# A change to a kernel

A Trainium2 kernel in Tile. Each change is traced through the code before it is run; then its result is given, and at the end why.

## The inputs

From the reference program:

~~~python
kernel_name = 'mk_seq_preln_d2_jaxref_r8_3889a9'
~~~

The reference program's inputs, by name, type and shape:

~~~text
L0_attn_x: float32 [4, 512, 256]
L0_attn_w_project: float32 [768, 256]
L0_attn_w_out: float32 [256, 256]
L0_ffn_router_w: float32 [2048, 256]
L0_ffn_router_b: float32 [2048]
L0_ffn_expert_w: float32 [8, 256, 256]
L0_ffn_expert_b: float32 [8, 256]
L1_attn_w_qkv: float32 [3072, 256]
L1_attn_w_proj: float32 [256, 2048]
L1_ffn_gate_W_packed: int32 [2048, 128]
L1_ffn_gate_scales: float32 [2048, 8]
L1_ffn_up_W_packed: int32 [2048, 128]
L1_ffn_up_scales: float32 [2048, 8]
L1_ffn_down_W_packed: int32 [256, 1024]
L1_ffn_down_scales: float32 [256, 64]
~~~

## The kernel

This version passes the check below. Parts that the changes do not touch are left out, as marked.

~~~python
from contextlib import ExitStack
import concourse.bass as bass
import concourse.tile as tile
from concourse import mybir
from concourse._compat import with_exitstack
from concourse.masks import make_identity
F32 = mybir.dt.float32
BF16 = mybir.dt.bfloat16
I32 = mybir.dt.int32
AF = mybir.ActivationFunctionType
ALU = mybir.AluOpType
AX = mybir.AxisListType
PSUM = bass.MemoryType.PSUM
P = 128
HID = 256
NS, NB = 4, 512
NT = 16
NC = 4
NBLK = 4
EPS = 1e-5
NEG = -1.0e30
NH0 = 16
NE = 8
NKV, HPK = 4, 4
# ... lines 25 to 27 left out
def tile_transformer(
# ... lines 29 to 34 left out
    bias: bass.AP,
# ... lines 36 to 45 left out
):
    nc = tc.nc
    const = ctx.enter_context(tc.tile_pool(name="const", bufs=1))
    xres = const.tile([P, NT, HID], F32, name="xres")
    def load_x(j):
        nc.sync.dma_start(
            out=xres[:, 4 * j : 4 * j + 4, :], in_=x[:, 4 * j : 4 * j + 4, :]
# ... lines 53 to 56 left out
    eps_t = const.tile([P, 1], F32, name="eps_t")
    nc.vector.memset(eps_t, EPS)
    half_t = const.tile([P, 1], F32, name="half_t")
    nc.vector.memset(half_t, 0.5)
    mask32 = const.tile([P, 32], F32, name="mask32")
    nc.vector.tensor_reduce(
        mask32, ident.rearrange("p (t b) -> p b t", b=32), AX.X, ALU.add
    )
    fold8 = const.tile([P, 8], F32, name="fold8")
    nc.vector.tensor_reduce(
        fold8, ident.rearrange("p (t b) -> p b t", b=8), AX.X, ALU.add
    )
    mask8 = const.tile([P, NS, 8], F32, name="mask8")
    nc.vector.tensor_copy(mask8, fold8.unsqueeze(1).to_broadcast([P, NS, 8]))
    dn = ctx.enter_context(ExitStack())
    ps_dn = dn.enter_context(tc.tile_pool(name="dn", bufs=2, space=PSUM))
    w_ffn0 = ctx.enter_context(ExitStack())
    wa = w_ffn0.enter_context(tc.tile_pool(name="w_ffn0", bufs=1, side="right"))
    rw = wa.tile([P, 2, NE, HID], F32, name="rw")
    ew = wa.tile([P, 2, NE, HID], F32, name="ew")
    bp = wa.tile([P, 512], BF16, name="bp")
# ... lines 78 to 94 stand in the diff
                dst = dst.rearrange("p (two k) -> p two k", two=2)
# ... lines 96 to 102 stand in the diff
            nc.tensor.transpose(ps[:, t, :], xn[:, t, hc * P : (hc + 1) * P], ident)
        return ps
    def normed_T(j, pool, small, ps_pool, tag, deinterleave=False, out_pool=None):
        xn = layernorm(j, pool, small, deinterleave)
        xT = (out_pool or pool).tile([P, 2, 512], F32, tag="xT", name=f"xT{j}")
        for hc in range(2):
            ps = transposed(xn, hc, ps_pool, tag, f"xT_ps{j}_{hc}")
            nc.scalar.copy(xT[:, hc, :], ps.rearrange("p t q -> p (t q)"))
        return xT
    def add_residual(g, ps):
        nc.vector.tensor_tensor(xres[:, g, :], xres[:, g, :], ps, ALU.add)
    xTs = {}
    def dense(ps, g, w, pair, bias_at):
        nc.tensor.matmul(
            ps, lhsT=sel[:, bias_at + pair, :], rhs=bp, start=True, stop=False
        )
        xT = xTs[g // 4]
        for hc in range(2):
            nc.tensor.matmul(
                ps, lhsT=xT[:, hc, (g % 4) * P : (g % 4 + 1) * P],
# ... lines 123 to 214 stand in the diff
        a2 = l0.enter_context(tc.tile_pool(name="l0_2", bufs=2))
        a3 = l0.enter_context(tc.tile_pool(name="l0_3", bufs=3))
        ps_sc = l0.enter_context(tc.tile_pool(name="l0_sc", bufs=5, space=PSUM))
        ps_mm = l0.enter_context(tc.tile_pool(name="l0_mm", bufs=1, space=PSUM))
        wp = w0.tile([P, 2, 768], F32, name="wp")
        for hc in range(2):
            eng = nc.sync if hc else nc.scalar
            eng.dma_start(out=wp[:, hc, :], in_=w_project[hc * P : (hc + 1) * P, :])
        wo = w0.tile([P, 2, HID], F32, name="wo")
        shift_row = mask32[:, 0:1]
        qk = w0.tile([P, 4, NBLK + 2, NS, P], F32, name="qk")
        maxes = [w0.tile([P, 4, 4, 32], F32, name=f"mx{i}") for i in range(2)]
        va = w0.tile([P, NBLK * NS * NH0 * 17 + 15], F32, name="va")
        per_block = NS * NH0 * 17
        def blank(j):
            eng = nc.vector if not j else nc.gpsimd
            eng.tensor_copy(
                qk[:, :, j].rearrange("p g s q -> p g (s q)"),
                shift_row.unsqueeze(1).to_broadcast([P, 4, 512]),
            )
            to = va.shape[1] if j == NBLK - 1 else (j + 1) * per_block
            eng.memset(va[:, j * per_block : to], 1.0)
        blank(0)
        for i in range(2):
            nc.gpsimd.memset(qk[:, :, NBLK + i].rearrange("p g s q -> p g (s q)"), 0.0)
            nc.gpsimd.memset(maxes[i], 0.0)
        ident_h = w0.tile([P, P], BF16, name="ident_h")
        nc.gpsimd.tensor_copy(ident_h, ident)
        later = w0.tile([P, P], BF16, name="later")
        nc.gpsimd.memset(later, 0.0)
        nc.gpsimd.affine_select(
            out=later, in_=later, compare_op=ALU.is_ge, fill=NEG,
            base=0, pattern=[[-1, P]], channel_multiplier=1,
        )
# ... lines 249 to 255 stand in the diff
                nc.sync.dma_start(out=bs[32 * i : 32 * i + 8, :], in_=bias)
            nc.gpsimd.tensor_copy(bh, bs)
            nc.gpsimd.tensor_copy(bp[0:32], bh[0:32])
            nc.gpsimd.tensor_tensor(br, bs, bh, ALU.subtract)
            nc.gpsimd.tensor_copy(bh, br)
            nc.gpsimd.tensor_copy(bp[32:64], bh[32:64])
            nc.gpsimd.tensor_tensor(br, br, bh, ALU.subtract)
            nc.gpsimd.tensor_copy(bp[64:96], br[64:96])
            for i in range(8):
                nc.gpsimd.tensor_copy(sel[:, i, :], mask32[:, i : i + 1].to_broadcast([P, P]))
        def load_pair(w, dram, n):
            hc, e = divmod(n, 4)
            tc.keep_in_program_order(
                nc.sync.dma_start(
                    out=w[:, hc, 2 * e : 2 * e + 2],
                    in_=dram[hc * P : (hc + 1) * P, 2 * e : 2 * e + 2],
                )
            )
        def project(j, xT, half, stage, i):
            at = 256 * (1 - i) + 128 * half
            ps = ps_dn.tile([P, 512], F32, tag="dn", name=f"qk_ps{j}_{half}_{i}")
            for hc in range(2):
                nc.tensor.matmul(
                    ps, lhsT=wp[:, hc, at : at + P],
                    rhs=xT[:, hc].rearrange("p s q -> p (s q)"), start=hc == 0, stop=hc == 1,
                )
            nc.scalar.copy(stage[:, i], ps)
            if i:
                to = 4 + j % 2
                for r in range(8):
                    h = 32 * (r % 4)
                    eng = nc.scalar if j == 0 and r % 2 else nc.sync
                    eng.dma_start(
                        out=qk[h + 1 : h + 17, 2 * half + r // 4, j : to + 1 : to - j].rearrange(
                            "p i s q -> p i (s q)"
                        ),
                        in_=stage[16 * r : 16 * r + 16],
                    )
        def values(j, xT, s):
            ps = ps_dn.tile([P, 2, HID], F32, tag="dn", name=f"v_ps{j}_{s}")
            for i in range(2):
                for hc in range(2):
                    nc.tensor.matmul(
                        ps[:, i], lhsT=xT[:, hc, s + i], rhs=wp[:, hc, 512:768],
                        start=hc == 0, stop=hc == 1,
                    )
            at = j * per_block
            to = va[:, at : at + per_block].rearrange("p (s h d) -> p s h d", s=NS, d=17)
            nc.scalar.copy(
# ... lines 305 to 330 stand in the diff
            n = (4, 2, 1, 1)[j]
            for s in range(NS):
                batches += [(j, s, range(g, g + n)) for g in range(0, 4, n)]
        NBT = len(batches)
        open_scores = {}
        def queries(j, g):
            return qk[:, g, 4 + j % 2]
        def greatest(n):
            j, s, gs = batches[n]
            nk = (j + 1) * P
            tiles = [ps_sc.tile([P, 512], F32, tag="sc", name=f"s1_{n}_{h}") for h in range(4)]
            for b, g in enumerate(gs):
# ... lines 343 to 350 left out
        def mask(n):
            j, s, gs = batches[n]
            nk, nb = (j + 1) * P, len(gs)
            tiles = open_scores.pop(n)
# ... lines 355 to 366 left out
        def shift(n):
            j, s, gs = batches[n]
            ps = ps_mm.tile([P, 4, P], F32, tag="mm", name=f"mxT_{n}")
# ... lines 370 to 375 left out
            nc.vector.tensor_tensor(q, q, ps[:, :nb], ALU.subtract)
        powers_of = {}
        def powers(n):
            j, s, gs = batches[n]
            nk, nb = (j + 1) * P, len(gs)
            tiles = [ps_sc.tile([P, 512], F32, tag="sc", name=f"s2_{n}_{h}") for h in range(4)]
            for b, g in enumerate(gs):
                for c in range(j + 1):
                    at = b * nk + c * P
                    for h in range(4):
                        r = slice(32 * h, 32 * h + 32)
                        nc.tensor.matmul(
                            tiles[h][:, at : at + P],
                            lhsT=qk[r, g, c, s, :], rhs=queries(j, g)[r, s],
                            start=True, stop=True,
                        )
            powers_of[n] = []
            for pair in range(2):
                pt = a3.tile([P, 2, 512], F32, tag="pt", name=f"pt_{n}_{pair}")
                for i in range(2):
                    nc.scalar.activation(
                        pt[:, i, : nb * nk], tiles[2 * pair + i][:, : nb * nk], AF.Exp, scale=0.25
                    )
                last = pt[:, :, : nb * nk].rearrange("p h (b k) -> p h b k", b=nb)[
                    :, :, :, j * P :
                ]
                pattern = [[0, 2], [0, nb], [1, P]]
                if nb == 1:
                    last, pattern = last[:, :, 0], [[0, 2], [1, P]]
                nc.gpsimd.affine_select(
                    out=last, in_=last, compare_op=ALU.is_ge, fill=0.0,
                    base=0, pattern=pattern, channel_multiplier=-1,
                )
                powers_of[n].append(pt)
        avs_of = {}
# ... lines 411 to 417 stand in the diff
                        at = c * per_block + (s * NH0 + 4 * g + r) * 17
                        of = (b * (j + 1) + c) * P
                        nc.tensor.matmul(
                            av[32 * r : 32 * r + 32, b], lhsT=va[:, at : at + 32],
                            rhs=powers_of[n][r // 2][:, r % 2, of : of + P],
                            start=b == 0 and c == 0, stop=b == nb - 1 and c == j,
                        )
            del powers_of[n]
            if gs[0] == 0:
                avs_of[j, s] = a2.tile([P, 4, P], F32, tag="avs", name=f"avs_{j}_{s}")
# ... lines 428 to 433 stand in the diff
                nc.tensor.transpose(
# ... lines 435 to 446 stand in the diff
            for k in range(2):
                nc.tensor.transpose(
# ... lines 449 to 459 stand in the diff
                        nc.tensor.matmul(
                            ps[:, i],
                            lhsT=aTs[j][:, k, 4 * (t + i) : 4 * (t + i) + 4].rearrange(
                                "p g s b -> p (g s b)"
# ... lines 464 to 474 stand in the diff
        nc.sync.dma_start(out=wo, in_=w_out.rearrange("(k p) o -> p k o", p=P))
# ... lines 476 to 520 stand in the diff
                load_pair(w, dram, 2 * n % 8 + 1)
            if n == 0:
                biases()
            if n in (3, 7):
                blank((n + 1) // 4 + 1)
# ... lines 526 to 535 stand in the diff
        sc = pool.tile(shape, F32, tag="dq_s", name=f"dq_s{n}")
        nc.sync.dma_start(out=wi, in_=packed)
        for b in range(8):
            nc.sync.dma_start(out=sc[16 * b : 16 * b + 16], in_=scales(b))
        for half, dst in enumerate((low, high)):
            mi = pool.tile(shape, I32, tag="dq_m", name=f"dq_m{n}_{half}")
            si = pool.tile(shape, I32, tag="dq_i", name=f"dq_i{n}_{half}")
            a = pool.tile(shape, F32, tag="dq_a", name=f"dq_a{n}_{half}")
            b_ = pool.tile(shape, F32, tag="dq_b", name=f"dq_b{n}_{half}")
            if half:
                nc.vector.tensor_scalar(
                    mi, wi, 4, 7, ALU.logical_shift_right, ALU.bitwise_and
                )
                nc.vector.tensor_scalar(
                    si, wi, 4, 8, ALU.logical_shift_right, ALU.bitwise_and
# ... lines 551 to 554 left out
            nc.vector.scalar_tensor_tensor(a, mi, 4.0, mi, ALU.max, ALU.add)
            nc.vector.tensor_scalar(b_, mi, 6.0, 2.0, ALU.max, ALU.mult)
            nc.vector.scalar_tensor_tensor(a, a, -16.0, b_, ALU.add, ALU.add)
            nc.vector.tensor_scalar(b_, si, -0.125, 0.5, ALU.mult, ALU.add)
            nc.vector.tensor_tensor(a, a, b_, ALU.mult)
            nc.vector.tensor_tensor(dst, a, sc, ALU.mult)
    def dequant_in(pool, name, w, s, dst, q):
        dequant(
            pool, f"{name}{q}",
            w[:, q].rearrange("p a k -> p (a k)"),
            lambda b: s[b : b + 1, q * 256 : (q + 1) * 256].to_broadcast([16, 256]),
# ... lines 566 to 568 left out
    with ExitStack() as l1:
        wb = l1.enter_context(tc.tile_pool(name="w_l1", bufs=1))
        wqkv = wb.tile([P, 2, NKV, HPK + 2, P], F32, name="wqkv")
        for hc in range(2):
            nc.sync.dma_start(out=wqkv[:, hc], in_=w_qkv[hc * P : (hc + 1) * P])
        wpj = wb.tile([P, NKV * HPK, HID], F32, name="wpj")
        nc.sync.dma_start(out=wpj, in_=w_proj.rearrange("(e p) h -> p e h", p=P))
        c1 = l1.enter_context(tc.tile_pool(name="l1_1", bufs=1))
        c2 = l1.enter_context(tc.tile_pool(name="l1_2", bufs=2))
        ps_mm = l1.enter_context(tc.tile_pool(name="l1_mm", bufs=4, space=PSUM))
        ps_y = l1.enter_context(tc.tile_pool(name="l1_y", bufs=1, space=PSUM))
        seen = mask8.rearrange("p s b -> p (s b)").unsqueeze(1).to_broadcast([P, 16, 32])
        state = {}
        def start_block(j):
            xT = normed_T(j, c1, c1, ps_mm, "mm")
            v = c1.tile([P, 4, NKV, P], F32, tag="v", name=f"v{j}")
            for t in range(4):
                ps = ps_mm.tile([P, 512], F32, tag="mm", name=f"v1_ps{j}_{t}")
                for hc in range(2):
                    nc.tensor.matmul(
                        ps, lhsT=xT[:, hc, t * P : (t + 1) * P], rhs=wqkv[:, hc, :, HPK + 1, :],
                        start=hc == 0, stop=hc == 1,
                    )
                nc.scalar.copy(v[:, t].rearrange("p k d -> p (k d)"), ps)
            state[j] = xT, v, []
        def probs(j, kv):
            xT, _, _ = state[j]
            n = f"{j}_{kv}"
            qT = c1.tile([P, HPK, 512], F32, tag="qT", name=f"qT{n}")
            kT = c1.tile([P, 512], F32, tag="kT", name=f"kT1_{n}")
            for h in range(HPK + 1):
                ps = ps_mm.tile([P, 512], F32, tag="mm", name=f"qk1_ps{n}_{h}")
                for hc in range(2):
                    nc.tensor.matmul(
                        ps, lhsT=wqkv[:, hc, kv, h, :], rhs=xT[:, hc, :],
                        start=hc == 0, stop=hc == 1,
                    )
                nc.scalar.copy(kT if h == HPK else qT[:, h, :], ps)
            ps = ps_mm.tile([P, 4, HPK, 32], F32, tag="mm", name=f"s_{n}")
# ... lines 608 to 614 left out
            sm = c1.tile([P, 16, 32], F32, tag="sm", name=f"sm{n}")
# ... lines 616 to 618 left out
            nc.vector.tensor_tensor(sm, sm, seen, ALU.mult)
            sc = c2.tile([P, 16, 4], F32, tag="sc", name=f"sc{n}")
            nc.vector.tensor_reduce(
                sc.rearrange("p i s -> p (i s)"),
                sm.rearrange("p i (s b) -> p (i s) b", b=8), AX.X, ALU.add,
            )
            mx = c2.tile([P, 16], F32, tag="mx", name=f"mx1_{n}")
            sub = c2.tile([P, 16, 4], F32, tag="sub", name=f"sub{n}")
            ex = c2.tile([P, 16, 4], F32, tag="ex", name=f"ex{n}")
            pr = c2.tile([P, 16, 4], F32, tag="pr", name=f"pr{n}")
            nc.vector.tensor_reduce(mx, sc, AX.X, ALU.max)
            nc.vector.tensor_tensor(
                sub, sc, mx.unsqueeze(2).to_broadcast([P, 16, 4]), ALU.subtract
            )
            nc.scalar.activation(ex, sub, AF.Exp, scale=SCALE1)
            nc.vector.tensor_reduce(mx, ex, AX.X, ALU.add)
            nc.vector.reciprocal(mx, mx)
            nc.vector.tensor_tensor(
                pr, ex, mx.unsqueeze(2).to_broadcast([P, 16, 4]), ALU.mult
            )
            return pr
        def mix(j, kv, pr):
            _, v, ys = state[j]
            if not kv:
                for i in range(2):
                    ys.append(ps_y.tile([P, 2, HID], F32, tag=f"y{i}", name=f"o1_{j}_{i}"))
            n = f"{j}_{kv}"
            full = c1.tile([P, 16, NS, 8], F32, tag="full", name=f"full{n}")
            nc.vector.tensor_tensor(
                full.rearrange("p i s b -> p (i s) b"),
                pr.rearrange("p i s -> p (i s)").unsqueeze(2).to_broadcast([P, 64, 8]),
                fold8.unsqueeze(1).to_broadcast([P, 64, 8]), ALU.mult,
            )
            pT = c1.tile([P, 4, HPK, 32], F32, tag="pT", name=f"pT{n}")
# ... lines 653 to 655 left out
            avs = [
                ps_mm.tile([P, 4, HPK, 32], F32, tag="mm", name=f"a_{n}_{c}") for c in range(NC)
            ]
            for t in range(4):
                for c in range(NC):
                    r = slice(32 * c, 32 * c + 32)
                    nc.tensor.matmul(
                        avs[c][:, t], lhsT=v[r, t, kv, :], rhs=pT[r, t], start=True, stop=True
                    )
            oT = c2.tile([P, HPK, 512], F32, tag="oT", name=f"oT{n}")
            oq = oT.rearrange("p h (t c q) -> p c t h q", c=NC, q=32)
            for c in range(NC):
                nc.scalar.copy(oq[:, c], avs[c])
            last = kv == NKV - 1
            for t in range(4):
                for h in range(HPK):
                    nc.tensor.matmul(
                        ys[t // 2][:, t % 2], lhsT=oT[:, h, t * P : (t + 1) * P],
                        rhs=wpj[:, HPK * kv + h, :],
                        start=kv == 0 and h == 0 and t % 2 == 0,
                        stop=last and h == HPK - 1 and t % 2 == 1,
                    )
                if last and t % 2:
                    both = xres[:, 4 * j + t - 1 : 4 * j + t + 1, :]
                    nc.vector.tensor_tensor(both, both, ys[t // 2], ALU.add)
        pending = None
        def attention_part(j, kv):
            nonlocal pending
            if kv == 0:
                if pending is not None:
                    mix(*pending)
                    pending = None
                start_block(j)
            pr = probs(j, kv)
# ... lines 690 to 704 stand in the diff
        wu = wc.tile([P, 2, NJ, 2, P], F32, name="wu")
# ... lines 706 to 712 stand in the diff
        mix(*pending)
    dn.close()
    with ExitStack() as f1:
        wd_p = f1.enter_context(tc.tile_pool(name="f1_w", bufs=1))
        d2 = f1.enter_context(tc.tile_pool(name="f1_2", bufs=2))
        d3 = f1.enter_context(tc.tile_pool(name="f1_3", bufs=3))
        ps_gu = f1.enter_context(tc.tile_pool(name="f1_gu", bufs=2, space=PSUM))
        ps_x = f1.enter_context(tc.tile_pool(name="f1_x", bufs=2, space=PSUM))
        ps_o = f1.enter_context(tc.tile_pool(name="f1_o", bufs=2, space=PSUM))
        wd = wd_p.tile([P, NJ, 2, HID], F32, name="wd")
        def inner(j):
            xT = normed_T(j, d2, d2, ps_x, "x", deinterleave=True)
            it = d2.tile([P, NJ, 2, 512], F32, tag="it", name=f"it{j}")
            for jj in range(NJ):
                if j == 0:
                    dequant(
                        d2, f"d{jj}", down_w[jj],
                        lambda b: down_s[jj, b : b + 1, :].to_broadcast([16, HID]),
                        wd[:, jj, 0], wd[:, jj, 1],
                    )
                for par in range(2):
                    n = f"{j}_{jj}_{par}"
                    gp = ps_gu.tile([P, 512], F32, tag="g", name=f"g_{n}")
                    up = ps_gu.tile([P, 512], F32, tag="u", name=f"u_{n}")
                    for w, ps in ((wg, gp), (wu, up)):
                        for half in range(2):
                            nc.tensor.matmul(
                                ps, lhsT=w[:, half, jj, par, :], rhs=xT[:, half, :],
                                start=half == 0, stop=half == 1,
                            )
                    sq = d3.tile([P, 512], F32, tag="sq", name=f"sq_{n}")
                    th = d3.tile([P, 512], F32, tag="th", name=f"th_{n}")
                    nc.scalar.activation(sq, gp, AF.Square)
                    nc.vector.tensor_scalar(sq, sq, 0.044715, 1.0, ALU.mult, ALU.add)
                    nc.vector.tensor_tensor(sq, sq, gp, ALU.mult)
                    nc.scalar.activation(th, sq, AF.Tanh, scale=0.7978845608028654)
                    nc.vector.scalar_tensor_tensor(th, th, 1.0, gp, ALU.add, ALU.mult)
                    nc.vector.scalar_tensor_tensor(
                        it[:, jj, par, :], th, 0.5, up, ALU.mult, ALU.mult
                    )
            return it
        def down(j, it):
            for t in range(4):
                ps = ps_o.tile([P, HID], F32, tag="o", name=f"y_{j}_{t}")
# ... lines 757 to 762 left out
            nc.sync.dma_start(
                out=out[:, 4 * j : 4 * j + 4, :], in_=xres[:, 4 * j : 4 * j + 4, :]
            )
        pending = None
        for j in range(NBLK):
            it = inner(j)
            if pending is not None:
# ... lines 770 to 772 left out
def kernel(**inputs):
    import numpy as np
    import concourse.bacc as bacc
    from concourse.bass_utils import run_bass_kernel_spmd
    a = {k: np.asarray(v) for k, v in inputs.items()}
# ... lines 778 to 780 left out
    laid = {
        "x": a["L0_attn_x"].reshape(NS, NT, NC, 8, HID).transpose(2, 0, 3, 1, 4)
        .reshape(P, NT, HID),
        "w_project": a["L0_attn_w_project"].T,
        "w_out": a["L0_attn_w_out"].T,
        "router_w": a["L0_ffn_router_w"].reshape(HID, NE, HID).transpose(2, 1, 0),
        "bias": np.concatenate(
            [
                a["L0_ffn_router_b"].reshape(HID, NE).T.reshape(4, 512),
# ... lines 790 to 793 left out
        "w_qkv": a["L1_attn_w_qkv"].T.reshape(HID, NKV, HPK + 2, P),
# ... lines 795 to 799 left out
        "down_w": a["L1_ffn_down_W_packed"].T.reshape(NJ, P, HID),
        "down_s": a["L1_ffn_down_scales"].T.reshape(NJ, 8, HID),
# ... lines 802 to 804 left out
    for name, m in laid.items():
        m = np.ascontiguousarray(m)
        arrays[f"in_{name}"] = m
        args.append(
            nc.dram_tensor(
# ... lines 810 to 812 left out
    args.append(nc.dram_tensor("out_0", (P, NT, HID), F32, kind="ExternalOutput").ap())
# ... lines 814 to 816 left out
    o = np.asarray(r.results[0]["out_0"]).reshape(NC, NS, 8, NT, HID)
    return np.ascontiguousarray(o.transpose(1, 3, 0, 2, 4)).reshape(NS, NB, HID)
~~~

## The check

Each version is built for the chip and then run in the instruction-level simulator with its race detector on. The run must end, and the outputs must be finite and agree with the reference within bounds. A version can fail by a data race, a semaphore race, a deadlock, NaN or inf, wrong values, a read of memory that it has not written, or a refusal by the build. The simulator fills memory that was never written with NaN and refuses most reads of bytes that still belong to an earlier tile. Tile gives a tile its slot at its first write; tiles of one tag take their slots in the order in which the code first writes them, while other ready work may be reordered; a deadlock over slots is found when the kernel is built. The race detector takes semaphore waits and drains, with what follows from them, as order. Queue order serves between TensorE's matmuls and transposes, except in the row-tile case below; on another engine it does not order a compute instruction's write after an earlier compute instruction's read, whatever the distance. It also counts as data races, when nothing orders them, two engines on one PSUM bank and 32-partition quadrant, reads included; two matmuls from different row tiles of one tiling mode into one bank and quadrant; and two Pool instructions in which different Q7 cores both read or both write the same 16 partitions, the cores being counted from each operand's start partition. A wait on an engine's compute instruction covers its earlier compute instructions. Most reads of SBUF or PSUM bytes last written under another tensor's name are refused, padding included.

## Change 1, to the kernel above

~~~diff
--- before.py
+++ after.py
@@ -78,17 +78,72 @@
     sel = wa.tile([P, 8, P], BF16, name="sel")
     b1 = w_ffn0.enter_context(tc.tile_pool(name="f0_1", bufs=1, side="right"))
     b2 = w_ffn0.enter_context(tc.tile_pool(name="f0_2", bufs=2, side="right"))
-    def layernorm(j, pool, small, deinterleave=False):
+    slot = 0
+    def need(engine, cost, gap=0, cond=None):
+        return engine, cost, gap, cond
+    class Stream:
+        def __init__(self, gen):
+            self.gen, self.last = gen, slot
+            self.next = next(gen, None)
+        def ready(self, left):
+            if self.next is None:
+                return False
+            engine, cost, gap, cond = self.next
+            return left[engine] > 0 and slot >= self.last + gap and (cond is None or cond())
+        def go(self):
+            engine, cost = self.next[:2]
+            self.last = slot
+            self.next = next(self.gen, None)
+            return engine, cost
+    streams = []
+    left = {"PE": 0.0, "DVE": 0.0}
+    def fill(**budget):
+        nonlocal slot
+        slot += 1
+        for engine, b in budget.items():
+            left[engine] = min(left[engine], 0.0) + b
+        again = True
+        while again:
+            again = False
+            for stream in list(streams):
+                while stream.ready(left):
+                    engine, cost = stream.go()
+                    left[engine] -= cost
+                    again = True
+                if stream.next is None:
+                    streams.remove(stream)
+    def rsqrt_guess(out, var, pool, n):
+        v = pool.tile([P, 4], F32, tag="rs_v", name=f"rs_v{n}")
+        i = pool.tile([P, 4], I32, tag="rs_i", name=f"rs_i{n}")
+        nc.vector.tensor_scalar(v, var, EPS, None, ALU.add)
+        nc.vector.tensor_scalar(i, v.bitcast(I32), 1, None, ALU.logical_shift_right)
+        nc.vector.tensor_scalar(
+            out.bitcast(I32), i, -1.0, float(0x5F3759DF), ALU.mult, ALU.add
+        )
+        return v
+    def rsqrt_steps(eng, out, v, pool, n):
+        u = pool.tile([P, 4], F32, tag="rs_u", name=f"rs_u{n}")
+        for _ in range(3):
+            eng.tensor_tensor(u, out, out, ALU.mult)
+            eng.tensor_tensor(u, u, v, ALU.mult)
+            eng.tensor_scalar(u, u, -0.5, 1.5, ALU.mult, ALU.add)
+            eng.tensor_tensor(out, out, u, ALU.mult)
+    def norm_pieces(j, pool, small, out, deinterleave=False, eng=None):
         st = small.tile([P, 4, 6], F32, tag="ln_st", name=f"ln_st{j}")
         mv = small.tile([P, 4, 2], F32, tag="ln_mv", name=f"ln_mv{j}")
         rs = small.tile([P, 4], F32, tag="ln_rs", name=f"ln_rs{j}")
+        for t in range(4):
+            if t % 2 == 0:
+                yield need("DVE", 1.0)
+            nc.vector.bn_stats(st[:, t, :], xres[:, 4 * j + t, :])
+            nc.vector.bn_aggr(mv[:, t, :], st[:, t, :])
+        yield need("DVE", 0.6)
+        v = rsqrt_guess(rs, mv[:, :, 1], small, j)
+        rsqrt_steps(eng or nc.gpsimd, rs, v, small, j)
         xn = pool.tile([P, 4, HID], F32, tag="xn", name=f"xn{j}")
         for t in range(4):
-            nc.vector.bn_stats(st[:, t, :], xres[:, 4 * j + t, :])
-            nc.vector.bn_aggr(mv[:, t, :], st[:, t, :])
-        nc.scalar.activation(rs, mv[:, :, 1], AF.Sqrt, bias=eps_t)
-        nc.vector.reciprocal(rs, rs)
-        for t in range(4):
+            if t % 2 == 0:
+                yield need("DVE", 0.9, 0 if t else 1)
             src, dst = xres[:, 4 * j + t, :], xn[:, t, :]
             if deinterleave:
                 src = src.rearrange("p (k two) -> p two k", two=2)
@@ -96,7 +151,12 @@
             nc.vector.tensor_scalar(
                 dst, src, mv[:, t, 0:1], rs[:, t : t + 1], ALU.subtract, ALU.mult
             )
-        return xn
+        out.append(xn)
+    def layernorm(j, pool, small, deinterleave=False):
+        out = []
+        for _ in norm_pieces(j, pool, small, out, deinterleave, nc.vector):
+            pass
+        return out[0]
     def transposed(xn, hc, ps_pool, tag, name):
         ps = ps_pool.tile([P, 4, P], F32, tag=tag, name=name)
         for t in range(4):
@@ -123,92 +183,121 @@
                 rhs=w[:, hc, 2 * pair : 2 * pair + 2, :].rearrange("p e o -> p (e o)"),
                 start=False, stop=hc == 1,
             )
-    blocks_done = []
-    logits = {}
-    def router_pair(g, pair):
-        if not pair:
-            if g % 4 == 0:
-                assert g // 4 in blocks_done
-                xTs[g // 4] = normed_T(g // 4, b1, b2, ps_dn, "dn", out_pool=b2)
-            logits[g] = b2.tile([P, NE, HID], F32, tag="lg", name=f"lg{g}")
-        ps = ps_dn.tile([P, 512], F32, tag="dn", name=f"lg_ps{g}_{pair}")
-        dense(ps, g, rw, pair, 0)
-        nc.scalar.copy(
-            logits[g][:, 2 * pair : 2 * pair + 2, :].rearrange("p e o -> p (e o)"), ps
-        )
-    def top2(g):
-        d = logits.pop(g)
+    logits, weights, halves = {}, {}, {}
+    def hidden_pieces(b):
+        out = []
+        yield from norm_pieces(b, b1, b2, out)
+        xT = b2.tile([P, 2, 512], F32, tag="xT", name=f"xT{b}")
+        for hc in range(2):
+            yield need("PE", 0.5, 1 - hc)
+            ps = transposed(out[0], hc, ps_dn, "dn", f"xT_ps{b}_{hc}")
+            nc.scalar.copy(xT[:, hc, :], ps.rearrange("p t q -> p (t q)"))
+        xTs[b] = xT
+    def product_pieces():
+        for g in range(NT + 2):
+            for pair in range(4):
+                if g < NT:
+                    yield need(
+                        "PE", 1.85, cond=lambda g=g: g // 4 in xTs and (g < 2 or g - 2 in weights)
+                    )
+                    if not pair:
+                        lg = b2.tile([P, NE, HID], F32, tag="lg", name=f"lg{g}")
+                    ps = ps_dn.tile([P, 512], F32, tag="dn", name=f"lg_ps{g}_{pair}")
+                    dense(ps, g, rw, pair, 0)
+                    nc.scalar.copy(
+                        lg[:, 2 * pair : 2 * pair + 2, :].rearrange("p e o -> p (e o)"), ps
+                    )
+                    if pair == 3:
+                        logits[g] = lg, slot
+                h = g - 2
+                if h >= 0:
+                    yield need(
+                        "PE", 1.85,
+                        cond=lambda h=h, pair=pair: h in weights and weights[h][1] < slot
+                        and (pair < 2 or (h, 0) in added) and (pair or not h or (h - 1, 1) in added),
+                    )
+                    c = weights[h][0]
+                    if pair % 2 == 0:
+                        part = b1.tile([P, 4, HID], F32, tag="part", name=f"part{h}_{pair}")
+                    ps = ps_dn.tile([P, 2, HID], F32, tag="dn", name=f"eo{h}_{pair}")
+                    dense(ps.rearrange("p e o -> p (e o)"), h, ew, pair, 4)
+                    for i in range(2):
+                        e = 2 * pair + i
+                        nc.scalar.mul(part[:, e % 4], ps[:, i], c[:, e : e + 1])
+                    if pair % 2:
+                        halves[h, pair // 2] = part, slot
+    added = set()
+    def addition_pieces():
+        for g in range(NT):
+            for half in range(2):
+                yield need(
+                    "DVE", 1.55,
+                    cond=lambda k=(g, half): k in halves and halves[k][1] < slot,
+                )
+                part = halves[g, half][0]
+                tt = nc.vector.tensor_tensor
+                tt(part[:, 0:2], part[:, 0:2], part[:, 2:4], ALU.add)
+                tt(part[:, 0], part[:, 0], part[:, 1], ALU.add)
+                tt(xres[:, g, :], xres[:, g, :], part[:, 0], ALU.add)
+                added.add((g, half))
+    def weight_pieces():
         tt, stt = nc.vector.tensor_tensor, nc.vector.scalar_tensor_tensor
-        hi4 = b1.tile([P, 4, HID], F32, tag="hi4", name=f"hi4_{g}")
-        lo4 = b1.tile([P, 4, HID], F32, tag="lo4", name=f"lo4_{g}")
-        m2 = b1.tile([P, HID], F32, tag="m2", name=f"m2_{g}")
-        gap = b1.tile([P, HID], F32, tag="gap", name=f"gap_{g}")
-        th = b1.tile([P, HID], F32, tag="th", name=f"th_{g}")
-        w1 = b1.tile([P, HID], F32, tag="w1", name=f"w1_{g}")
-        c1 = b2.tile([P, NE], F32, tag="c1", name=f"c1_{g}")
-        c2 = b2.tile([P, NE], F32, tag="c2", name=f"c2_{g}")
-        tt(hi4, d[:, 0:4], d[:, 4:8], ALU.max)
-        tt(lo4, d[:, 0:4], d[:, 4:8], ALU.min)
-        yield True
-        lo2, hi2 = lo4[:, 0:2], lo4[:, 2:4]
-        tt(lo2, lo2, lo4[:, 2:4], ALU.max)
-        tt(hi2, hi4[:, 0:2], hi4[:, 2:4], ALU.max)
-        tt(hi4[:, 0:2], hi4[:, 0:2], hi4[:, 2:4], ALU.min)
-        tt(lo2, lo2, hi4[:, 0:2], ALU.max)
-        tt(gap, hi2[:, 0], hi2[:, 1], ALU.min)
-        tt(m2, lo2[:, 0], lo2[:, 1], ALU.max)
-        tt(m2, m2, gap, ALU.max)
-        tt(gap, hi2[:, 0], hi2[:, 1], ALU.max)
-        tt(gap, gap, m2, ALU.subtract)
-        nc.scalar.activation(th, gap, AF.Tanh, scale=0.5)
-        nc.scalar.activation(w1, th, AF.Identity, bias=half_t, scale=0.5)
-        yield True
-        nc.gpsimd.tensor_tensor(
-            d, d, m2.unsqueeze(1).to_broadcast([P, NE, HID]), ALU.subtract
-        )
-        left = gap
-        nc.vector.tensor_scalar(left, gap, 0.0, 1.0, ALU.is_equal, ALU.add)
-        tt(left, left, th, ALU.subtract)
-        for e in range(NE):
-            take = b2.tile([P, HID], F32, tag="take", name=f"take_{g}_{e}")
-            stt(
-                take, d[:, e], 0.0, left, ALU.is_equal, ALU.min, accum_out=c2[:, e : e + 1]
-            )
-            if e < NE - 1:
-                tt(left, left, take, ALU.subtract)
-            junk = b2.tile([P, HID], BF16, tag="junk", name=f"junk_{g}_{e}")
-            stt(junk, d[:, e], 0.0, w1, ALU.is_gt, ALU.mult, accum_out=c1[:, e : e + 1])
-            if e == 3:
-                yield True
-        stt(c1, c2, 0.5, c1, ALU.mult, ALU.add)
-        weights[g] = c1
-        yield True
-    weights = {}
-    def expert_pair(g, pair):
-        c = weights[g]
-        ps = ps_dn.tile([P, 2, HID], F32, tag="dn", name=f"eo{g}_{pair}")
-        dense(ps.rearrange("p e o -> p (e o)"), g, ew, pair, 4)
-        part = b2.tile([P, 2, HID], F32, tag="part", name=f"part{g}_{pair}")
-        for i in range(2):
-            e = 2 * pair + i
-            nc.scalar.mul(part[:, i], ps[:, i], c[:, e : e + 1])
-            nc.gpsimd.tensor_tensor(xres[:, g, :], xres[:, g, :], part[:, i], ALU.add)
-    def expert_pieces():
-        for pair in range(4):
-            router_pair(0, pair)
-            yield
-        for g in range(NT + 1):
-            steps = top2(g) if g < NT else None
-            for pair in range(4):
-                if steps is not None:
-                    next(steps)
-                if g + 1 < NT:
-                    router_pair(g + 1, pair)
-                yield
-                if g:
-                    expert_pair(g - 1, pair)
-                yield
-    pieces = expert_pieces()
+        for g in range(NT):
+            yield need("DVE", 1.25, cond=lambda: g in logits and logits[g][1] < slot)
+            d = logits.pop(g)[0]
+            hi4 = b1.tile([P, 4, HID], F32, tag="hi4", name=f"hi4_{g}")
+            lo4 = b1.tile([P, 4, HID], F32, tag="lo4", name=f"lo4_{g}")
+            m2 = b1.tile([P, HID], F32, tag="m2", name=f"m2_{g}")
+            gap = b1.tile([P, HID], F32, tag="gap", name=f"gap_{g}")
+            th = b1.tile([P, HID], F32, tag="th", name=f"th_{g}")
+            w1 = b1.tile([P, HID], F32, tag="w1", name=f"w1_{g}")
+            c1 = b2.tile([P, NE], F32, tag="c1", name=f"c1_{g}")
+            sums = b2.tile([P, NE + 1], F32, tag="sums", name=f"sums_{g}")
+            tt(hi4, d[:, 0:4], d[:, 4:8], ALU.max)
+            yield need("DVE", 1.25)
+            tt(lo4, d[:, 0:4], d[:, 4:8], ALU.min)
+            yield need("DVE", 1.4)
+            lo2, hi2 = lo4[:, 0:2], lo4[:, 2:4]
+            tt(lo2, lo2, lo4[:, 2:4], ALU.max)
+            tt(hi2, hi4[:, 0:2], hi4[:, 2:4], ALU.max)
+            yield need("DVE", 1.4)
+            tt(hi4[:, 0:2], hi4[:, 0:2], hi4[:, 2:4], ALU.min)
+            tt(lo2, lo2, hi4[:, 0:2], ALU.max)
+            yield need("DVE", 1.7)
+            tt(gap, hi2[:, 0], hi2[:, 1], ALU.min)
+            tt(m2, lo2[:, 0], lo2[:, 1], ALU.max)
+            tt(m2, m2, gap, ALU.max)
+            tt(gap, hi2[:, 0], hi2[:, 1], ALU.max)
+            tt(gap, gap, m2, ALU.subtract)
+            nc.scalar.activation(th, gap, AF.Tanh, scale=0.5)
+            nc.scalar.activation(w1, th, AF.Identity, bias=half_t, scale=0.5)
+            for e in (0, 4):
+                yield need("DVE", 1.25)
+                tt(
+                    d[:, e : e + 4], d[:, e : e + 4],
+                    m2.unsqueeze(1).to_broadcast([P, 4, HID]), ALU.subtract,
+                )
+            yield need("DVE", 0.7, 1)
+            owing = b2.tile([P, HID], F32, tag="owing", name=f"owing_{g}_")
+            nc.vector.tensor_scalar(gap, gap, 0.0, -1.0, ALU.is_equal, ALU.mult)
+            stt(owing, th, -1.0, gap, ALU.add, ALU.add)
+            nc.vector.memset(sums[:, NE : NE + 1], 0.0)
+            for e in range(NE):
+                spare = b2.tile([P, HID], BF16, tag="spare", name=f"spare_{g}_{e}")
+                nc.scalar.activation(
+                    spare, owing, AF.Relu, scale=-1.0, accum_out=sums[:, e : e + 1]
+                )
+                yield need("DVE", 0.95)
+                junk = b2.tile([P, HID], BF16, tag="junk", name=f"junk_{g}_{e}")
+                stt(junk, d[:, e], 0.0, w1, ALU.is_gt, ALU.mult, accum_out=c1[:, e : e + 1])
+                if e < NE - 1:
+                    less = b2.tile([P, HID], F32, tag="owing", name=f"owing_{g}_{e}")
+                    stt(less, d[:, e], 0.0, owing, ALU.is_equal, ALU.add)
+                    owing = less
+            yield need("DVE", 0.3, 1)
+            tt(sums[:, :NE], sums[:, :NE], sums[:, 1:], ALU.subtract)
+            stt(c1, sums[:, :NE], 0.5, c1, ALU.mult, ALU.add)
+            weights[g] = c1, slot
     with ExitStack() as l0:
         w0 = l0.enter_context(tc.tile_pool(name="w_l0", bufs=1))
         a1 = l0.enter_context(tc.tile_pool(name="l0_1", bufs=1))
@@ -249,7 +338,7 @@
         def biases():
             bs = a3.tile([P, 512], F32, tag="pt", name="bs")
             br = a3.tile([P, 512], F32, tag="pt", name="br")
-            bh = a2.tile([P, 512], BF16, tag="oq", name="bh")
+            bh = a1.tile([P, 512], BF16, tag="oq", name="bh")
             nc.gpsimd.memset(bs, 0.0)
             nc.gpsimd.memset(bp, 0.0)
             for i in range(3):
@@ -305,26 +394,26 @@
                 to[:, s : s + 2, :, 0:16], ps.rearrange("p s (h d) -> p s h d", d=16)
             )
         def prepare(j):
-            xn = layernorm(j, b1, b2)
-            yield True
+            out = []
+            yield from norm_pieces(j, b1, b2, out)
             xT = a1.tile([P, 2, NS, P], F32, tag="xT0", name=f"xT0_{j}")
             for hc in range(2):
-                ps = transposed(xn, hc, ps_dn, "dn", f"x0_ps{j}_{hc}")
+                yield need("PE", 0.5, 1 - hc)
+                ps = transposed(out[0], hc, ps_dn, "dn", f"x0_ps{j}_{hc}")
                 nc.scalar.copy(
                     xT[:, hc].rearrange("p s (g b) -> p s g b", b=8),
                     ps.rearrange("p t q -> p (t q)").rearrange(
                         "p (g s b) -> p s g b", s=NS, b=8
                     ),
                 )
-                yield True
             for half in range(2):
                 stage = a1.tile([P, 2, 512], F32, tag="stage", name=f"stage{j}_{half}")
                 for i in range(2):
+                    yield need("PE", 1.75, 0 if half or i else 1)
                     project(j, xT, half, stage, i)
-                    yield True
             for s in (0, 2):
+                yield need("PE", 1.75)
                 values(j, xT, s)
-                yield True
         AHEAD = 400
         batches = []
         for j in range(NBLK):
@@ -411,7 +500,7 @@
         def mixed(n):
             j, s, gs = batches[n]
             nb = len(gs)
-            av = ps_mm.tile([P, 4, P], F32, tag="mm", name=f"av_{n}")
+            av = ps_dn.tile([P, 4, P], F32, tag="dn", name=f"av_{n}")
             for b, g in enumerate(gs):
                 for c in range(j + 1):
                     for r in range(4):
@@ -428,6 +517,7 @@
             nc.scalar.copy(avs_of[j, s][:, gs[0] : gs[0] + nb], av[:, :nb])
         aTs = {}
         def divided(j, s):
+            yield need("PE", 0.5, 1)
             avs = avs_of.pop((j, s))
             ps = ps_dn.tile([P, NH0, 32], F32, tag="dn", name=f"av_T{j}_{s}")
             for g in range(4):
@@ -435,12 +525,13 @@
                     ps[:, 4 * g : 4 * g + 4].rearrange("p h d -> p (h d)"), avs[:, g], ident
                 )
             rden = a2.tile([P, NH0], F32, tag="rden", name=f"rden_{j}_{s}")
+            oq = a1.tile([P, NH0, 16], F32, tag="oq", name=f"oq_{j}_{s}")
+            yield need("DVE", 0.7, 1)
             nc.vector.reciprocal(rden, ps[:, :, 16])
-            oq = a2.tile([P, NH0, 16], F32, tag="oq", name=f"oq_{j}_{s}")
             nc.vector.tensor_tensor(
                 oq, ps[:, :, 0:16], rden.unsqueeze(2).to_broadcast([P, NH0, 16]), ALU.mult
             )
-            yield True
+            yield need("PE", 0.3, 1)
             if not s:
                 aTs[j] = a1.tile([P, 2, 16, NS, 8], F32, tag="aT", name=f"aT{j}")
             ps = ps_dn.tile([P, 2, P], F32, tag="dn", name=f"oq_T{j}_{s}")
@@ -449,11 +540,10 @@
                     ps[:, k], oq[:, 8 * k : 8 * k + 8].rearrange("p h d -> p (h d)"), ident
                 )
             nc.scalar.copy(aTs[j][:, :, :, s, :], ps.rearrange("p k (g b) -> p k g b", b=8))
-            yield True
-            if s == NS - 1:
-                yield from attended(j)
-        def attended(j):
+            if s < NS - 1:
+                return
             for t in (0, 2):
+                yield need("PE", 1.75, 1)
                 ps = ps_dn.tile([P, 2, HID], F32, tag="dn", name=f"o0_{j}_{t}")
                 for i in range(2):
                     for k in range(2):
@@ -464,11 +554,10 @@
                             ),
                             rhs=wo[:, k, :], start=k == 0, stop=k == 1,
                         )
+                yield need("DVE", 0.7, 1)
                 both = xres[:, 4 * j + t : 4 * j + t + 2, :]
                 nc.vector.tensor_tensor(both, both, ps, ALU.add)
-                yield True
-            blocks_done.append(j)
-        l0.enter_context(tc.manual_schedule(engines={mybir.EngineType.PE}))
+            streams.insert(len(streams) - experts_from, Stream(hidden_pieces(j)))
         load_x(1)
         for piece in prepare(0):
             pass
@@ -476,45 +565,30 @@
         blank(1)
         greatest(0)
         mask(0)
-        done = []
-        owed = 0.0
+        streams += [Stream(addition_pieces()), Stream(weight_pieces()), Stream(product_pieces())]
+        experts_from = 3
         for n in range(NBT):
             j, s, gs = batches[n]
-            new = not n or batches[n - 1][0] != j
-            if new:
-                inputs = prepare(j + 1) if j + 1 < NBLK else iter(())
-                rate = 9 / (sum(b[0] == j for b in batches) - 1)
-                due = 0.0
-            if n + 1 < NBT:
-                if batches[n + 1][0] != j:
-                    for piece in inputs:
-                        pass
+            if (not n or batches[n - 1][0] != j) and j + 1 < NBLK:
+                inputs = Stream(prepare(j + 1))
+                streams.insert(0, inputs)
+            if n + 1 < NBT and batches[n + 1][0] != j:
+                while inputs.next is not None:
+                    fill(PE=2.0, DVE=2.0)
             with tc.high_priority(offset=AHEAD):
                 if n + 1 < NBT:
                     greatest(n + 1)
                 shift(n)
                 if n + 1 < NBT:
                     mask(n + 1)
-            for slot in range(2):
-                if slot:
-                    with tc.high_priority(offset=AHEAD):
-                        if n:
-                            mixed(n - 1)
-                        powers(n)
-                    if n and batches[n - 1][2][-1] == 3:
-                        done.append(divided(*batches[n - 1][:2]))
-                    for _ in range(2 if j < 2 else 1):
-                        while done and next(done[0], None) is None:
-                            done.pop(0)
-                    due += rate
-                    while due >= 1.0:
-                        due -= 1.0
-                        next(inputs, None)
-                if blocks_done:
-                    owed += 0.8
-                while owed >= 1.0:
-                    owed -= 1.0
-                    next(pieces)
+            fill(PE=(4.0, 2.0, 1.8, 1.6)[j], DVE=2.2)
+            with tc.high_priority(offset=AHEAD):
+                if n:
+                    mixed(n - 1)
+                powers(n)
+            if n and batches[n - 1][2][-1] == 3:
+                streams.insert(0, Stream(divided(*batches[n - 1][:2])))
+            fill(PE=(4.0, 2.4, 2.2, 2.0)[j], DVE=2.2)
             if n < 8:
                 w, dram = (rw, router_w) if n < 4 else (ew, expert_w)
                 load_pair(w, dram, 2 * n % 8)
@@ -526,10 +600,9 @@
             if n in (2, 6):
                 load_x(n // 4 + 2)
         mixed(NBT - 1)
-        done.append(divided(*batches[NBT - 1][:2]))
-        for results in done:
-            for piece in results:
-                pass
+        streams.insert(0, Stream(divided(*batches[NBT - 1][:2])))
+        while NBLK - 1 not in xTs:
+            fill(PE=2.0, DVE=2.0)
     def dequant(pool, n, packed, scales, low, high):
         shape = list(low.shape)
         wi = pool.tile(shape, I32, tag="dq_w", name=f"dq_w{n}")
@@ -690,15 +763,14 @@
             if pending is not None:
                 mix(*pending)
             pending = (j, kv, pr)
-        def some_pieces(n):
-            for _ in range(n):
-                next(pieces, None)
-        some_pieces(8)
+        for _ in range(4):
+            fill(PE=2.0, DVE=3.0)
         for j in range(2):
             for kv in range(NKV):
                 attention_part(j, kv)
-                some_pieces(10)
-        assert next(pieces, None) is None
+                for _ in range(12):
+                    fill(PE=2.0, DVE=3.0)
+        assert not streams
         w_ffn0.close()
         wc = ctx.enter_context(tc.tile_pool(name="w_ffn1", bufs=1, side="right"))
         wg = wc.tile([P, 2, NJ, 2, P], F32, name="wg")
@@ -706,7 +778,8 @@
         dq = l1.enter_context(tc.tile_pool(name="l1_dq", bufs=2))
         for j in range(2, NBLK):
             for kv in range(NKV):
-                attention_part(j, kv)
+                with tc.high_priority(offset=150):
+                    attention_part(j, kv)
                 q = NKV * (j - 2) + kv
                 dequant_in(dq, "g", gate_w, gate_s, wg, q)
                 dequant_in(dq, "u", up_w, up_s, wu, q)
~~~

### Trace

**1. Hunks in order.**
- Hunk 1 adds `Stream`/`fill` with trace-time budgets. It replaces Sqrt/reciprocal by `rsqrt_guess` and `rsqrt_steps` (tags rs_v, rs_i, rs_u) and turns layernorm into `norm_pieces`.
- Hunk 2 returns through `out`.
- Hunk 3 splits the experts into `hidden_pieces`, `product_pieces`, `addition_pieces` and `weight_pieces`. Tags: xn, part (b1, 1 slot); xT, lg, c1, sums, owing, spare, junk (b2, 2 slots); dn (2 banks).
- `bh`/`oq` move to a1. `prepare` and `divided` become streams; `av` moves from ps_mm to ps_dn.
- The PE manual schedule is removed, and `hidden_pieces(j)` becomes a stream inserted ahead of the experts.
- The batch loop uses `fill`. The l0 tail loops until block 3 is in `xTs`. l1 runs 4 + 8·12 fills; later attention gets high priority.

**2. rsqrt.** `i` is the shifted bits; `i*-1 + 0x5F3759DF` is computed in fp32, an error of the order of a hundred bit units, harmless in a guess. Three Newton steps take about 3% to below 1e-6. Operands are SBUF, legal on Vector and Pool, all from partition 0. Closed by the step count.

**3. Weights.** The old `left` is 1+eq−th; `owing` is its negative. Relu with scale −1 sums max(left−count,0); `tt(sums[:, :NE], sums[:, :NE], sums[:,1:], ...)` gives each expert's take. `sums[:, NE]` is memset to 0, correct since one hit ends an untied gap and two hits end a tie. The overlapping operand reads one element ahead of the write; the Trainium skill's VectorE page gives `tensor_tensor` no two-port mode, so no half-split order arises. Values agree.

**4. `part` (1 slot).** Pair 2 of h waits for `(h, 0) in added`, and pair 0 waits for `(h - 1, 1)`. The reader is therefore traced before the next first write. Closed by those conditions.

**5. `oq` (1 slot), `bh`.** Both are 1024 bytes; `bh` is written at n=0, before any `oq`. `oq` is fully written before its transposes. No stale read.

**6. PSUM without the manual schedule.** Banks: dn 2 + sc 5 + mm 1 = 8. `powers` gives each row tile its own `tiles[h]`, and `mixed` starts each quadrant separately. Same-tile matmuls keep queue order. No conflict seen.

**7. Can the xT slots stall?** `xT = b2.tile([P, 2, 512], F32, tag="xT", ...)` sits in `bufs=2`, so xT2 takes xT0's slot and xT3 takes xT1's. A slot is freed only after all readers. The readers of xT1 are the router products g=4..7 and also `dense(..., h, ew, pair, 4)` for h=4..7, where h = g−2; the last is at product index 9. `hidden_pieces` has no condition asking that these be traced. Formerly xT2 was made at router g=8, after every xT0 reader.

**8. When is hidden(3) traced?** `while NBLK - 1 not in xTs: fill(PE=2.0, DVE=2.0)` forces it before l0 ends. Batches number 4, 8, 16, 16. Count slots from the start of block 1.
- divided(0,3) is inserted after slot 1 and takes one step per slot: 2, 3, 4, 5, 6, 7, 8. hidden(0) then needs slots 8 to 11.
- Products start near slot 11, and logits[0] is ready about slot 15, so weights[0] starts near 16.
- Blocks 2 and 3 are slots 17 to 80. The tail for divided(3,3) and hidden(3) is about 11 slots.

**9. Could index 9 be traced by then?** The dense with h=7 needs weights[0..7]. One g costs DVE 1.25+1.25+1.4+1.4+1.7+2.5+0.7+7.6+0.3 = 18.1, so eight cost 145. The additions required through (6,1) cost 7·3.1 = 22. prepare(3) costs 4.4, hidden(1..3) about 13, divided and attended about 10. That is about 194. Supply from slot 15 is 66·2.2 + 11·2 = 167, with unused remainder discarded by `min(left[engine], 0.0) + b`. Index 9 is thus well after hidden(3); about five or six weights exist by then. hidden(2), near slot 60, is similarly early: xT0's last reader h=3 needs weights[3], near slot 65.

**10. Does early tracing merely delay?** In hidden(3), `transposed(out[0], 0, ps_dn, "dn", ...)` and the hc=1 call first-write two dn tiles. Their only readers are `nc.scalar.copy(xT[:, hc, :], ...)`, whose destination needs xT3's slot. So:
- the copies wait for xT1's release;
- that release waits for the remaining densities h≤7, each of which writes a later tile of tag dn;
- tag dn has 2 slots, both held by `xT_ps3_0` and `xT_ps3_1`, and first writes follow code order, so those products cannot pass ahead.
Correction of a word: "densities" means `dense` calls. The cycle is closed: xT3 → xT1's readers → dn → the copies into xT3. Reordering other ready work cannot break it.

**11. Other held dn tiles.** In `divided`, `ps` is held across a slot, but its reader is a DVE op that writes no dn tile itself, and where it waits for `oq`'s slot, tag dn's second slot can serve the transposes that free it, so that only delays. xn (1 slot): prepare(j+2) finishes its transposes around slot 4 of a block, hidden(j) begins around 8. No cycle there.

**12. Order into layer 1.** additions for g<4 finish near slot 77, and l1 starts near 95; g<8 finish before block 1. The final `assert not streams` has roughly ten slots to spare by the same estimate.

**13. Weighing.** The arithmetic and banks hold. The missing condition on the hidden stream yields a slot cycle at hidden(3), and probably already at hidden(2). It does not depend on run-time timing, and should be found while the kernel is built, before any value is computed. The forecast is a deadlock.

Verdict before the run: it deadlocks (chance of passing: 10 in 100).

### Result

The version deadlocked.

~~~text
DeadlockException: Deadlock detected!
Tile pt_34_1_3735 (needed by I-3736, InstActivation from kernel.py::485) is waiting for a slot of tag 'pt' of pool 'l0_3' (bufs=3); all of that tag's slots are held by pt_33_0_3638, pt_33_1_3642, pt_34_0_3731.
Tile xT2_3598 (needed by I-3656, InstTensorCopy from kernel.py::194) is waiting for a slot of tag 'xT' of pool 'f0_2' (bufs=2); all of that tag's slots are held by xT0_1328, xT1_2159.
Tile av_33_3693 (needed by I-3694, InstMatmult from kernel.py::509) is waiting for a slot of tag 'dn' of pool 'dn' (bufs=2); all of that tag's slots are held by xT_ps2_0_3651, xT_ps2_1_3657.
Tile s2_35_3_3808 (needed by I-3812, InstMatmult from kernel.py::476) is waiting for a slot of tag 'sc' of pool 'l0_sc' (bufs=5); all of that tag's slots are held by s2_34_2_3713, s2_34_3_3714, s2_35_0_3805, s2_35_1_3806, s2_35_2_3807.
Tile sums_7_4845 (needed by I-5009, InstMemset from kernel.py::284) is waiting for a slot of tag 'sums' of pool 'f0_2' (bufs=2); all of that tag's slots are held by sums_5_4215, sums_6_4628.
If the tiles on a line above must be live at the same time, raise bufs= for their tag or give some of them another tag.
  line 887, in kernel: with tile.TileContext(nc) as tc:
~~~

## Trying a fix

Step 10 found this cycle, which step 13 expected already at `hidden(2)`: `xT2_3598` waits while `xT0_1328` and `xT1_2159` hold tag `xT`; `xT_ps2_0_3651` and `xT_ps2_1_3657` hold `dn`, which `av_33_3693` needs. `hidden_pieces` must wait until the old `xT`'s last `dense` is traced.

~~~diff
--- before.py
+++ after.py
@@ -187,4 +187,5 @@
     def hidden_pieces(b):
         out = []
+        yield need("DVE", 0.0, cond=lambda: b < 2 or (4 * b - 5, 1) in halves)
         yield from norm_pieces(b, b1, b2, out)
         xT = b2.tile([P, 2, 512], F32, tag="xT", name=f"xT{b}")
~~~

`halves[3, 1]` and `halves[7, 1]` are set after the last `dense` reads of xT0 and xT1, so neither reused slot waits for later `dn` work. Gating before the norm leaves `xn` unheld. Of the `xTs`, product indices 5 and 9 need only `xTs[1]` and `xTs[2]`, so on that count tracing progresses. The layer-0 tail takes more fills, leaving less expert work for the 100 later ones. A hidden race or another slot cycle remains the main risk. Chance of passing: 79 in 100.

The patched version passed the check.

The passing run confirms that gating `hidden_pieces` breaks the cycle and that `assert not streams` holds; the patched version was not run on a chip. It cures the fault, giving up the early norm of blocks 2 and 3. "need only" describes the router condition on `xTs`: the expert calls also read `xTs[0]` and `xTs[1]`, already made. Only gaps, budgets and the order of the streams separate `xn` in `hidden(0)` and `hidden(1)` from `prepare`; a condition there would be sturdier.

## Why change 1 failed

The stated slot rule decides the case: tiles of one tag are first written in code order, so a `dense` call that is traced later and still has to read the old `xT` cannot get its own `dn` tile before the earlier holders of `dn` are released. Before the change, `normed_T` for block 2 was called inside `router_pair(8, 0)`, one sequence with `expert_pair`, which had traced h=3 three rounds earlier. That sequence, and no written condition, kept the `xT` ring safe.

On a chip. The build stops while the instructions are being ordered, so no program exists and nothing reaches a chip.

The trace in hindsight. Steps 7 and 10 decided it. Step 13 places the cycle "at hidden(3), and probably already at hidden(2)"; the failing build stopped at hidden(2). Step 8's count agrees: the block 2 transposes are traced at the second fill of batch 33, slot 60 from the start of block 1, against "near slot 60" in step 9. Step 9's sums recount: 18.1 per g, about 194 wanted against 167 supplied. Step 12's "ten slots to spare" and "near slot 77" remain estimates: the passing run shows that the streams are empty in time in the patched version, but not by how much.

To carry over. When a producer is moved ahead in the code, look for readers of the tile whose slot it will reuse that are now traced after it. Such a reader may only delay the producer, but if data, the order of first writes within a tag or a fixed engine order such as a manual schedule puts it behind the producer, or the reader itself, directly or through other work, needs a slot that cannot be freed before the producer has run, as with a tag that holds the producer's inputs, then the build deadlocks.
